# A change to a kernel

A Trainium2 kernel in raw Bass. Each change is traced through the code before it is run; then its result is given, and at the end why.

## The inputs

The reference program's inputs, by name, type and shape:

~~~text
L0_attn_x: float32 [2, 4096, 256]
L0_attn_time_mix_r: float32 [1, 1, 256]
L0_attn_time_mix_k: float32 [1, 1, 256]
L0_attn_time_mix_v: float32 [1, 1, 256]
L0_attn_W_r: float32 [256, 256]
L0_attn_W_k: float32 [256, 256]
L0_attn_W_v: float32 [256, 256]
L0_attn_W_o: float32 [256, 256]
L0_attn_time_decay: float32 [16, 16]
L0_attn_time_first: float32 [16, 16]
L0_attn_ln_gamma: float32 [256]
L0_attn_ln_beta: float32 [256]
L0_ffn_wqkv: float32 [2, 256, 1536]
L0_ffn_q_scale: float32 [2, 64]
L0_ffn_k_scale: float32 [2, 64]
L0_ffn_wo: float32 [2, 512, 256]
L0_ffn_ln_g: float32 [2, 256]
L0_ffn_ln_b: float32 [2, 256]
L0_ffn_w1: float32 [2, 256, 1364]
L0_ffn_b1: float32 [2, 1364]
L0_ffn_w2: float32 [2, 682, 256]
L0_ffn_b2: float32 [2, 256]
~~~

## The kernel

This version passes the check below. Parts that the changes do not touch are left out, as marked.

~~~python
from contextlib import ExitStack
import numpy as np
import concourse.bass as bass
from concourse import mybir
F32 = mybir.dt.float32
F32R = mybir.dt.float32r
ALU = mybir.AluOpType
ACT = mybir.ActivationFunctionType
AX_X = mybir.AxisListType.X
NB = 2
T = 4096
NWIN = T // 128
NG = NB * NWIN
C = 256
CH = 256
NCH = T // CH
HID = 682
TAIL = HID - 5 * 128
LOW = -1.0e38
MASKED = -1.0e30
EPS_W = 1e-8
EPS_LN = 1e-5
VEC = {"mix_r": 0, "mix_k": 2, "mix_v": 4, "decay": 6, "first": 8, "gamma": 10, "beta": 12,
       "lg": 14, "lb": 18, "b1a": 22, "b1g": 34}
NVEC = 46
class Queues:
    def __init__(self, nc, ctx):
        self.nc, self.ctx = nc, ctx
        self.sems, self.count = {}, {}
        self.q = {"pe": [], "act": [], "dve": [], "pool": [], "sp": []}
    def op(self, eng, fn, waits=(), sig=None, by=1):
        mark = None
        if sig is not None:
            if sig not in self.sems:
                self.sems[sig] = self.ctx.enter_context(self.nc.semaphore(sig))
                self.count[sig] = 0
            self.count[sig] += by
            mark = (sig, self.count[sig])
        self.q[eng].append((fn, [w for w in waits if w is not None], sig, by))
        return mark
    def run(self, eng, e):
        seen = {}
        for fn, waits, sig, by in self.q[eng]:
            for s, v in waits:
                if seen.get(s, 0) < v:
                    e.wait_ge(self.sems[s], v)
                    seen[s] = v
            if fn is None:
                continue
            ins = fn(e)
            if sig is not None:
                ins.then_inc(self.sems[sig], by)
def build(nc, x, wrkvo, wqkv, wo, w1, w2, b2, vec, qsk, tab, ident_d, grp_d, mask_d, out):
    ctx = ExitStack()
    with ctx:
        Q = Queues(nc, ctx)
        op = Q.op
        rwkv_d = nc.dram_tensor("rwkv_scratch", (NB, 2, 128, T), F32, kind="Internal").ap()
        x1_d = nc.dram_tensor("x1_scratch", (NB, T, C), F32, kind="Internal").ap()
        y_d = nc.dram_tensor("y_scratch", (NB, T, C), F32, kind="Internal").ap()
        def sb(name, shape, c=ctx, dt=F32):
            return c.enter_context(nc.sbuf_tensor(name, [128] + shape, dt))
        def pair(name, shape):
            return [sb(name + p, shape, dt=F32R) for p in "hl"]
        def weight_scratch(name, shape):
            return [nc.dram_tensor(name + p, tuple([128] + shape), F32, kind="Internal").ap() for p in "hl"]
# ... lines 67 to 70 left out
        PS = ctx.enter_context(nc.psum_tensor("ps", [128, 8, 512], F32))
# ... lines 72 to 74 left out
        WQ = pair("WQ", [2, 1536])
        WO = pair("WO", [4, 256])
# ... lines 77 to 84 left out
        def V(name, i):
            return vecs[:, VEC[name] + i:VEC[name] + i + 1]
        def dma(dst, src, waits, sig):
            return op("sp", lambda e: e.dma_start(dst, src), waits, sig, 16)
# ... lines 89 to 91 left out
        MH = op("pool", lambda e: e.memset(mhalf[:, :], -0.5), [], "mh")
        def inv_sqrt(ap, src, sig):
            w = ap.shape[-1]
            return op("pool", lambda e: e.tensor_tensor(ap, ap, mhalf[:, 0:w], ALU.pow), [src, MH], sig)
        EPSM = op("dve", lambda e: e.memset(epsw[:, :], EPS_W), [], "cst")
        m = op("act", lambda e: e.activation(wdec[:, :], vecs[:, VEC["decay"]:VEC["decay"] + 2], ACT.Exp),
               [LD0], "wdec_e")
        m = op("dve", lambda e: e.tensor_scalar(wdec[:, :], wdec[:, :], -1.0, None, ALU.mult), [m, LD0], "wdec")
        WU = op("dve", lambda e: e.tensor_tensor(wu[:, :], wdec[:, :], vecs[:, VEC["first"]:VEC["first"] + 2],
                                                 ALU.add), [m], "wdec")
        held = [[] for _ in range(8)]
        turn = [0]
        def bank():
            b = turn[0] % 8
            turn[0] += 1
            free, held[b] = held[b], None
            return b, list(free)
        def before(name, n, *rest):
            return M[(name, n, *rest)] if n >= 0 else None
        with ExitStack() as c1:
# ... lines 112 to 118 left out
            sg = sb("sg", [8, 2, CH], c1)
            mS = sb("mS", [4, 2, CH + 1], c1)
            bS = sb("bS", [3, 2, CH + 1], c1)
            aS = sb("aS", [2, 2, CH + 1], c1)
            Bc = sb("Bc", [NB, 2], c1)
            q1 = sb("q1", [2, 2, CH], c1)
            km = sb("km", [2, 2, CH], c1)
            BS = sb("BS", [2, 2, CH], c1)
            q2 = sb("q2", [2, CH], c1)
            f = sb("f", [2, 4, 2, CH], c1)
            n2 = sb("n2", [2, 2, CH], c1)
            num = sb("num", [2, 2, CH], c1)
            den = sb("den", [2, 2, CH], c1)
            rw = sb("rw", [2, 2, CH], c1)
# ... lines 133 to 140 left out
            LDW = dma(Wp1[:, :, :, :].rearrange("p m k n -> p (m k) n"),
                      wrkvo[0:3].rearrange("m (k p) n -> p (m k) n", p=128), [], "ldw")
            for m_, name in enumerate(("mix_r", "mix_k", "mix_v")):
                for c in range(2):
                    w = op("dve", lambda e, m_=m_, c=c, name=name: e.tensor_scalar(
                        Wc[:, m_, c, :], Wp1[:, m_, c, :], V(name, c), None, ALU.mult), [LDW, LD0], "wmix")
                    WMIX = op("dve", lambda e, m_=m_, c=c: e.tensor_tensor(
                        Wp1[:, m_, c, :], Wp1[:, m_, c, :], Wc[:, m_, c, :], ALU.subtract), [w], "wmix")
            op("dve", lambda e: e.memset(xT[:, :, :, 0:1], 0.0), [], "cst")
            op("dve", lambda e: e.memset(mS[:, :, :, 0:1], LOW), [], "cst")
            op("dve", lambda e: e.memset(aS[:, :, :, 0:1], 0.0), [], "cst")
            op("dve", lambda e: e.memset(Bc[:, :, :], 0.0), [], "cst")
            CST = op("dve", lambda e: e.memset(bS[:, :, :, 0:1], LOW), [], "cst")
            M = {}
            chunks = [(b, j) for j in range(NCH) for b in range(NB)]
            N = len(chunks)
            def load_chunk(n):
                b, j = chunks[n]
                M["ldx", n] = dma(xc[:, n % 4, :, :],
                                  x[b, j * CH:(j + 1) * CH, :].rearrange("(w p) c -> p w c", p=128),
                                  [before("xtr", n - 4)], f"ldx{n % 4}")
            def r_stats(n):
                p = n % 2
                for w in range(2):
                    s = op("dve", lambda e, w=w: e.bn_stats(mvs[:, p, w, :], xc[:, n % 4, w, :]),
                           [M["ldx", n], before("xn", n - 2)], "a_st")
                    g = op("dve", lambda e, w=w: e.bn_aggr(mva[:, p, w, :], mvs[:, p, w, :]), [s], "a_ag")
                r = op("dve", lambda e: e.tensor_scalar(rsd[:, p, :], mva[:, p, :, 1], EPS_LN, None, ALU.add),
                       [g], "a_rs")
                M["rsd", n] = inv_sqrt(rsd[:, p, :], r, "a_rq")
            def r_norm(n):
                p = n % 2
                for w in range(2):
                    M["xn", n] = op("dve", lambda e, w=w: e.tensor_scalar(
                        xc[:, n % 4, w, :], xc[:, n % 4, w, :], mva[:, p, w, 0:1], rsd[:, p, w:w + 1],
                        ALU.subtract, ALU.mult), [M["rsd", n]], "xn")
            def r_turn(n):
                p = n % 2
                k, free = bank()
# ... lines 180 to 185 left out
                last = None
                used = before("rkv", n - 2, 2)
                if n >= 2:
                    last = op("act", lambda e: e.activation(xT[:, p, :, 0:1], xT[:, p, :, CH:CH + 1], ACT.Copy),
                              [used, M["xT", n - 2]], "xTc")
                M["xT", n] = op("act", lambda e: e.activation(
                    xT[:, p, :, 1:CH + 1], PS[:, k, :].rearrange("p (c t) -> p c t", c=2), ACT.Copy),
                    [M["xtr", n], last, used, CST], "xT")
                held[k] = [M["xT", n]]
            def r_rkv(n):
                p = n % 2
                for i, (wsel, dst, fn, R, last) in enumerate(((1, kS, ACT.Copy, 6, "q2"), (2, vS, ACT.Copy, 7, "n2"),
                                                              (0, sg, ACT.Sigmoid, 8, "ns"))):
                    k, free = bank()
                    for g in range(2):
                        for c in range(2):
                            for a, W in enumerate((Wp1, Wc)):
                                M["rkv", n, i] = op("pe", lambda e, g=g, c=c, a=a, W=W, k=k, wsel=wsel: e.matmul(
                                    PS[:, k, g * 256:(g + 1) * 256], W[:, wsel, c, g * 128:(g + 1) * 128],
                                    xT[:, p, c, a:a + CH], start=(c + a == 0), stop=(c + a == 2)),
                                    [M["xT", n], WMIX] + free, "rkv" if (g, c, a) == (1, 1, 1) else None)
                    ws = [M["rkv", n, i], before(last, n - R)] + ([before("evv", n - R)] if i == 1 else [])
                    M["ev", n, i] = op("act", lambda e, k=k, dst=dst, fn=fn, R=R: e.activation(
                        dst[:, n % R, :, :], PS[:, k, :].rearrange("p (g t) -> p g t", g=2), fn), ws, "ev")
                    held[k] = [M["ev", n, i]]
            def r_max(n):
                s, p = n % 4, n % 2
                c = None
                if n >= 2:
                    c = op("dve", lambda e: e.tensor_copy(mS[:, s, :, 0:1], mS[:, (n - 2) % 4, :, CH:CH + 1]),
                           [M["msc", n - 2], before("q1", n - 4)], "msc0")
                for g in range(2):
                    M["msc", n] = op("dve", lambda e, g=g: e.tensor_tensor_scan(
                        mS[:, s, g, 1:CH + 1], wdec[:, g:g + 1].broadcast_to([128, CH]), kS[:, n % 6, g, :],
                        mS[:, s, g, 0:1], ALU.add, ALU.max), [M["ev", n, 0], c, WU, CST, before("bS", n - 4)], "msc")
                for g in range(2):
                    M["q1", n] = op("dve", lambda e, g=g: e.scalar_tensor_tensor(
                        out=q1[:, p, g, :], in0=mS[:, s, g, 0:CH], scalar=wdec[:, g:g + 1], in1=mS[:, s, g, 1:CH + 1],
                        op0=ALU.add, op1=ALU.subtract), [M["msc", n], before("bsc", n - 2)], "q1")
                M["km", n] = op("pool", lambda e: e.tensor_tensor(km[:, p, :, :], kS[:, n % 6, :, :],
                                                                  mS[:, s, :, 1:CH + 1], ALU.subtract),
                                [M["msc", n], before("bsc", n - 2)], "km")
            def r_weights(n):
                p = n % 2
                M["ec", n] = op("act", lambda e: e.activation(q1[:, p, :, :], q1[:, p, :, :], ACT.Exp),
                                [M["q1", n]], "ec")
                M["ed", n] = op("act", lambda e: e.activation(km[:, p, :, :], km[:, p, :, :], ACT.Exp),
                                [M["km", n]], "ed")
            def r_sum(n):
                b, p = chunks[n][0], n % 2
                for g in range(2):
                    M["bsc", n] = op("dve", lambda e, g=g: e.tensor_tensor_scan(
                        BS[:, p, g, :], q1[:, p, g, :], km[:, p, g, :], Bc[:, b, g:g + 1], ALU.mult, ALU.add),
                        [M["ec", n], M["ed", n], before("Bc", n - 2), before("bS", n - 2), CST], "bsc")
                M["Bc", n] = op("dve", lambda e: e.tensor_copy(Bc[:, b, :], BS[:, p, :, CH - 1]), [M["bsc", n]], "Bc")
            def r_log(n):
                p, s = n % 2, n % 3
                M["lB", n] = op("act", lambda e: e.activation(BS[:, p, :, :], BS[:, p, :, :], ACT.Ln,
                                                              bias=epsw[:, 0:1]), [M["Bc", n], EPSM], "lB")
                c = None
                if n >= 2:
                    c = op("pool", lambda e: e.tensor_copy(bS[:, s, :, 0:1], bS[:, (n - 2) % 3, :, CH:CH + 1]),
                           [M["bS", n - 2], before("q2", n - 3)], "bSc")
                M["bS", n] = op("pool", lambda e: e.tensor_tensor(bS[:, s, :, 1:CH + 1], mS[:, n % 4, :, 1:CH + 1],
                                                                  BS[:, p, :, :], ALU.add),
                                [M["lB", n], c, before("q2", n - 3), CST], "bS")
            def r_q(n):
                s, p = n % 3, n % 2
                for g in range(2):
                    M["q2", n] = op("dve", lambda e, g=g: e.scalar_tensor_tensor(
                        out=q2[:, g, :], in0=bS[:, s, g, 0:CH], scalar=wdec[:, g:g + 1], in1=kS[:, n % 6, g, :],
                        op0=ALU.add, op1=ALU.subtract), [M["bS", n], before("f", n - 1, 2)], "q2")
                used = [M["q2", n], before("dn", n - 2), before("n1", n - 2)]
                for i, o in ((1, ALU.max), (0, ALU.min)):
                    M["f", n, i] = op("dve", lambda e, i=i, o=o: e.tensor_scalar(f[:, p, i, :, :], q2[:, :, :], 0.0,
                                                                                 None, o), used, "f")
                for i, o in ((3, ALU.max), (2, ALU.min)):
                    for g in range(2):
                        M["f", n, i] = op("dve", lambda e, i=i, g=g, o=o: e.tensor_scalar(
                            f[:, p, i, g, :], q2[:, g, :], wu[:, g:g + 1], 0.0, ALU.subtract, o), used, "f")
            def r_exps(n):
                p = n % 2
                for i, sc_ in ((1, -1.0), (3, -1.0), (0, 1.0), (2, 1.0)):
                    M["xe", n, i] = op("act", lambda e, i=i, sc_=sc_: e.activation(
                        f[:, p, i, :, :], f[:, p, i, :, :], ACT.Exp, scale=sc_), [M["f", n, i]], "xe")
                M["evv", n] = op("pool", lambda e: e.tensor_tensor(f[:, p, 1, :, :], f[:, p, 1, :, :],
                                                                   vS[:, n % 7, :, :], ALU.mult), [M["xe", n, 1]], "evv")
                M["n2", n] = op("pool", lambda e: e.tensor_tensor(n2[:, p, :, :], f[:, p, 3, :, :], vS[:, n % 7, :, :],
                                                                  ALU.mult), [M["xe", n, 3], before("num", n - 2)], "n2")
            def r_acc(n):
                p = n % 2
                c = None
                if n >= 2:
                    c = op("dve", lambda e: e.tensor_copy(aS[:, p, :, 0:1], aS[:, p, :, CH:CH + 1]),
                           [M["asc", n - 2], M["n1", n - 2]], "asc0")
                for g in range(2):
                    M["asc", n] = op("dve", lambda e, g=g: e.tensor_tensor_scan(
                        aS[:, p, g, 1:CH + 1], f[:, p, 0, g, :], f[:, p, 1, g, :], aS[:, p, g, 0:1], ALU.mult, ALU.add),
                        [M["xe", n, 0], M["evv", n], c, CST], "asc")
                M["dn", n] = op("dve", lambda e: e.scalar_tensor_tensor(
                    out=den[:, p, :, :], in0=f[:, p, 2, :, :], scalar=epsw[:, 0:1], in1=f[:, p, 3, :, :],
                    op0=ALU.add, op1=ALU.add), [M["xe", n, 2], M["xe", n, 3], EPSM, before("rw", n - 2)], "dn")
                M["n1", n] = op("dve", lambda e: e.tensor_tensor(num[:, p, :, :], f[:, p, 2, :, :], aS[:, p, :, 0:CH],
                                                                 ALU.mult),
                                [M["xe", n, 2], M["asc", n], before("rw", n - 2)], "n1")
                M["num", n] = op("dve", lambda e: e.tensor_tensor(num[:, p, :, :], num[:, p, :, :], n2[:, p, :, :],
                                                                  ALU.add), [M["n1", n], M["n2", n]], "num")
            def r_logden(n):
                p = n % 2
                M["ld", n] = op("act", lambda e: e.activation(den[:, p, :, :], den[:, p, :, :], ACT.Ln), [M["dn", n]],
                                "ld")
            def r_recip(n):
                p = n % 2
                M["rd", n] = op("act", lambda e: e.activation(den[:, p, :, :], den[:, p, :, :], ACT.Exp, scale=-1.0),
                                [M["ld", n]], "rd")
            def r_gate(n):
                p = n % 2
                M["ns", n] = op("pool", lambda e: e.tensor_tensor(num[:, p, :, :], num[:, p, :, :], sg[:, n % 8, :, :],
                                                                  ALU.mult), [M["num", n], M["ev", n, 2]], "ns")
            def r_out(n):
                b, j = chunks[n]
                p = n % 2
                M["rw", n] = op("dve", lambda e: e.tensor_tensor(rw[:, p, :, :], num[:, p, :, :], den[:, p, :, :],
                                                                 ALU.mult),
                                [M["ns", n], M["rd", n], before("str", n - 2), before("bst", n - 2)], "rw")
                for g in range(2):
                    M["bst", n] = op("dve", lambda e, g=g: e.bn_stats(bst[:, b, g, j, :], rw[:, p, g, :]),
                                     [M["rw", n]], "bst")
                M["str", n] = dma(rwkv_d[b, :, :, j * CH:(j + 1) * CH].rearrange("g p t -> p g t"), rw[:, p, :, :],
                                  [M["rw", n]], f"str{p}")
            def weight_pieces(l):
                w = w1[l].rearrange("(k p) n -> p k n", p=128)
                A, tl = slice(0, 128), slice(0, TAIL)
                ps = [(WQ, lambda t, k=k, o=o: t[:, k, o:o + 768], A, 768,
                       [(A, 0, 768, wqkv[l, k * 128:(k + 1) * 128, o:o + 768], 0)])
                      for k in range(2) for o in (0, 768)]
                ps += [(WO, lambda t, k=k: t[:, k:k + 2, :].rearrange("p k n -> p (k n)"), A, 512,
                        [(A, 0, 512, wo[l, k * 128:(k + 2) * 128, :].rearrange("(k p) n -> p k n", p=128), 2)])
                       for k in (0, 2)]
                for k in range(2):
                    ps.append((W1, lambda t, k=k: t[:, k, 0:640], A, 640, [(A, 0, 640, w[:, k, 0:640], 0)]))
                    ps.append((W1, lambda t, k=k: t[:, k, 640:1386], A, 746,
                               [(A, 0, 640, w[:, k, HID:HID + 640], 0), (A, 640, TAIL, w[:, k, 640:HID], 0),
                                (A, 704, TAIL, w[:, k, HID + 640:2 * HID], 0)]))
                ps += [(W2, lambda t, k=k, m=m: t[:, k:k + m, :].rearrange("p k n -> p (k n)"), A, m * 256,
                        [(A, 0, m * 256, w2[l, k * 128:(k + m) * 128, :].rearrange("(k p) n -> p k n", p=128), m)])
                       for k, m in ((0, 3), (3, 2))]
                ps.append((W2, lambda t: t[0:TAIL + 1, 5, :], slice(0, TAIL + 1), 256,
                           [(tl, 0, 256, w2[l, 640:HID, :], 0), (slice(TAIL, TAIL + 1), 0, 256, b2[l:l + 1, :], 0)]))
                return ps
            half = len(weight_pieces(0))
            LW = {}
            def load_piece(i):
                l, (tiles, view, rows, n, parts) = todo[i]
                used = SPLIT[i - 2] if i >= 2 else None
                zero = None
                if n == 746:
                    zero = op("pool", lambda e: e.memset(raw[:, i % 2, 640 + TAIL:704], 0.0), [used], "w_z")
                for r, c, w, src, k in parts:
                    dst = raw[r, i % 2, c:c + w]
                    m = dma(dst.rearrange("p (k n) -> p k n", k=k) if k else dst, src, [used], f"w_ld{i % 2}")
                LW[i] = [m, zero]
            def split_piece(i):
                l, (tiles, view, rows, n, parts) = todo[i]
                src = raw[rows, i % 2, 0:n]
                ws = LW[i] + ([] if l else [WST])
                h = op("act", lambda e: e.activation(view(tiles[0]), src, ACT.Copy), ws, "w_hi")
                SPLIT.append(op("pool", lambda e: e.tensor_tensor(view(tiles[1]), src, view(tiles[0]).bitcast(F32),
                                                                  ALU.subtract), ws + [h], "w_lo"))
            def store_layer():
                for a in (0, 1):
                    for d, t in ((wq_d, WQ), (wo_d, WO), (w1_d, W1)):
                        dma(d[a], t[a][:, :, :].bitcast(F32), [SPLIT[-1]], "w_st")
                    dma(w2_d[a][:, 0:5, :], W2[a][:, 0:5, :].bitcast(F32), [SPLIT[-1]], "w_st")
                    m = dma(w2_d[a][0:TAIL + 1, 5, :], W2[a][0:TAIL + 1, 5, :].bitcast(F32), [SPLIT[-1]], "w_st")
                return m
            ORDER1 = [(11, r_logden), (7, r_log), (11, r_gate), (12, r_out), (9, r_exps), (5, r_weights),
                      (11, r_recip), (10, r_acc), (8, r_q), (6, r_sum), (4, r_max), (3, r_rkv), (2, r_turn),
                      (1, r_norm), (0, r_stats)]
            todo = [(l, p) for l in (1, 0) for p in weight_pieces(l)]
            split_load = {(1 if i < half else 5) + i: i for i in range(2 * half)}
            SPLIT = []
            WST = None
            load_chunk(0)
            load_chunk(1)
            for t in range(N + 13):
                for d, stage in ORDER1:
                    if 0 <= t - d < N:
                        stage(t - d)
                if t + 2 < N:
                    load_chunk(t + 2)
                if t - 1 in split_load:
                    split_piece(split_load[t - 1])
                    if len(SPLIT) == half:
                        WST = store_layer()
                if t in split_load:
                    load_piece(split_load[t])
            SPLIT_DONE = [SPLIT[-1], WST]
# ... lines 384 to 393 left out
            m = op("dve", lambda e: e.tensor_tensor(gtm[:, :, :, 2], gtm[:, :, :, 1], gtm[:, :, :, 1], ALU.mult),
                   [m], "g2")
            m = op("dve", lambda e: e.tensor_tensor(gtm[:, :, :, 3], gtm[:, :, :, 2], gmv[:, :, :, 1], ALU.add),
                   [m], "g2")
            G3 = op("pe", lambda e: e.matmul(PS[:, 1, 0:4], grp[:, :], gtm[:, :, :, 3].rearrange("p b g -> p (b g)"),
                                             start=True, stop=True), [m], "g1")
            m = op("dve", lambda e: e.tensor_scalar(gsc[:, :, :], PS[:, 1, 0:4].rearrange("p (b g) -> p b g", b=2),
                                                    EPS_LN, None, ALU.add), [G3], "g2")
            m = inv_sqrt(gsc[:, :, :].rearrange("p b g -> p (b g)"), m, "g4")
            for b in range(NB):
# ... lines 404 to 408 left out
            for b in range(NB):
                GN = op("dve", lambda e, b=b: e.tensor_tensor(gsh[:, b, :], vecs[:, VEC["beta"]:VEC["beta"] + 2],
                                                              gtm[:, b, :, 1], ALU.subtract), [m], "g2")
            STORED = [M["str", N - 1], M["str", N - 2]]
        U = 2 * NG
        NY, NV, NX = 9, 5, 7
# ... lines 415 to 444 left out
        PT = sb("PT", [8, 256])
# ... lines 446 to 462 left out
        END = op("dve", lambda e: e.memset(uT[1][0:64, 5, :].bitcast(F32), 0.0), [], "end")
        for eng in ("pe", "act", "pool", "sp"):
            op(eng, None, [END])
        dma(mask[:, :, :], mask_d, [END], "ld2")
        LD2 = dma(qsks[:, :, :], qsk, [END], "ld2")
        M = {}
        def first_win(n):
            return n % NWIN == 0
        def place(n):
            l, g = divmod(n, NG)
            return l, g, g // NWIN, g % NWIN
        def mm3(dst, L, R, start, stop, waits, sig):
            prods = ((0, 0), (1, 0), (0, 1))
            for i, (a, b) in enumerate(prods):
                last = op("pe", lambda e, a=a, b=b, i=i: e.matmul(dst, L(a), R(b), start=start and i == 0,
                                                                  stop=stop and i == 2),
                          waits, sig if i == 2 else None)
            return last
        def high(dst, src, waits, sig):
            return op("act", lambda e: e.activation(dst, src, ACT.Copy), waits, sig)
        def low(dst, src, hi, waits, sig, eng="dve"):
            return op(eng, lambda e: e.tensor_tensor(dst, src, hi.bitcast(F32), ALU.subtract), waits, sig)
        WREADY = {}
        def loads(n):
            l, g, b, w = place(n)
            rows = slice(w * 128, (w + 1) * 128)
            if l == 0:
                M["lrk", n] = dma(rk[:, n % 2, :, :], rwkv_d[b, :, :, rows].rearrange("g p t -> p g t"),
                                  [before("nT", n - 2)] + STORED, f"lrk{n % 2}")
        def load_x(n):
            l, g, b, w = place(n)
            if l == 0:
                M["lxi", n] = dma(xin[:, n % 2, :], x[b, w * 128:(w + 1) * 128, :], [before("x1", n - 2)],
                                  f"lxi{n % 2}")
        def load_y(n):
            l, g, b, w = place(n)
            rows = slice(w * 128, (w + 1) * 128)
            if l:
                M["y", n] = dma(y[:, n % NY, :], y_d[b, rows, :], [M["x2", n - NY], M["sty", g]], f"ly{n % 4}")
        def load_tab(n):
            l, g, b, w = place(n)
            rows = slice(w * 128, (w + 1) * 128)
            M["ltb", n] = dma(tb[:, n % 2, :], tab[rows, :], [before("rt", n - 2)], f"ltb{n % 2}")
        def load_x1(n):
            l, g, b, w = place(n)
            if l:
                M["lx1", n] = dma(x1i[:, n % 2, :], x1_d[b, w * 128:(w + 1) * 128, :],
                                  [M["stx", g], M["os", n - 2] if g >= 2 else None], f"lx1{n % 2}")
        def pre_norm(n):
            l, g, b, w = place(n)
            if l:
                return
            for c in range(2):
                M["nT", n] = op("pool", lambda e, c=c: e.tensor_scalar(
                    nT[:, c, :], rk[:, n % 2, c, :], gsc[:, b, c:c + 1], gsh[:, b, c:c + 1], ALU.mult, ALU.add),
                    [M["lrk", n], before("p0", n - 1), GN], "nT")
        def pre_mm(n):
            l, g, b, w = place(n)
            if l:
# ... lines 522 to 535 left out
            M["r0", n] = inv_sqrt(r0[:, :], a, "r0")
        def pre_y(n):
            if n < NG:
                M["y", n] = M["y0", n] = op("dve", lambda e: e.tensor_scalar(
                    y[:, n % NY, :], x1[:, n % 2, :], mv0[:, 0:1], r0[:, 0:1], ALU.subtract, ALU.mult),
                    [M["r0", n], before("x2", n - NY)], "y0")
        def a_rt(n):
            l = n // NG
            M["rt", n] = op("pool", lambda e: e.tensor_tensor(rt[:, n % 2, :], tb[:, n % 2, :], qsks[:, l, :],
                                                              ALU.mult),
                            [M["ltb", n], LD2, before("rope", n - 2, 0)], "rt")
        def a_hT(n):
            k, free = bank()
            for c in range(2):
# ... lines 550 to 564 left out
            M["hT", n] = c0 + [h, lo]
        def a_qkv(n, i):
            l = n // NG
            k, free = bank()
            M["qb", n, i] = k
            for c in range(2):
                M["p2", n, i] = mm3(PS[:, k, :], lambda a, c=c: hT[a][:, c, 1 - c:129 - c],
                                    lambda a, c=c: WQ[a][:, c, i * 512:(i + 1) * 512], c == 0, c == 1,
                                    M["hT", n] + free + [WREADY.get(("q", l))], "p2" if c else None)
        def a_square(n, i):
            k = M["qb", n, i]
            M["sq", n, i] = op("act", lambda e: e.activation(sq[:, i * 512:(i + 1) * 512], PS[:, k, :], ACT.Square),
                               [M["p2", n, i], before("ss", n - 1)], "sq")
        def a_rope(n, i):
            k = M["qb", n, i]
            X = PS[:, k, :].rearrange("p (h d) -> p h d", h=8)
            A = Ar[:, i * 512:(i + 1) * 512].rearrange("p (h d) -> p h d", h=8)
            B = Br[:, i * 512:(i + 1) * 512].rearrange("p (h d) -> p h d", h=8)
# ... lines 583 to 590 left out
            held[k] = [M["rope", n, i]]
        def a_v(n):
            k = M["qb", n, 2]
            src = PS[:, k, :].rearrange("p (h d) -> p h d", h=8)
            s = n % NV
            used = before("p6", n - NV + 1, 1)
            M["v", n] = high(vv[:, s, :, :], src, [M["p2", n, 2], used], "v")
            held[k] = [M["v", n]]
        def a_sums(n):
            M["ss", n] = op("dve", lambda e: e.tensor_reduce(
                ss[:, :], sq[:, :].rearrange("p (h d) -> p h d", h=16), AX_X, ALU.add),
                [M["sq", n, 0], M["sq", n, 1]], "ss")
            M["rsm", n] = op("dve", lambda e: e.tensor_scalar(rs[:, n % 2, :], ss[:, :], 1e-24, None, ALU.max),
                             [M["ss", n], before("kn", n - 2), before("sc", n - 2)], "rsm")
        def a_rot(n):
            for i, name in ((1, "kr"), (0, "qr")):
                r = slice(i * 512, (i + 1) * 512)
                M[name, n] = op("pool", lambda e, r=r: e.tensor_tensor(Ar[:, r], Ar[:, r], Br[:, r], ALU.add),
                                [M["rope", n, i]], name)
        def a_scale(n):
            M["rs", n] = inv_sqrt(rs[:, n % 2, :], M["rsm", n], "rs")
            A = Ar[:, 512:1024].rearrange("p (h d) -> p h d", h=8)
            M["kn", n] = op("pool", lambda e: e.tensor_tensor(
                A, A, rs[:, n % 2, 8:16].unsqueeze(2).broadcast_to([128, 8, 64]), ALU.mult),
                [M["kr", n], M["rs", n]], "kn")
            M["sc", n] = op("pool", lambda e: e.tensor_scalar(sc[:, n % 4, :], rs[:, n % 2, 0:8], 8.0, None, ALU.mult),
                            [M["rs", n], before("ex", n - 4, 1)], "sc")
        def a_qkT(n, i):
            k, free = bank()
            for c in range(4):
# ... lines 621 to 629 left out
            M["qkT", n, i] = lo
        def a_stack(n, i):
            lo_, hi_ = slice(0, 64), slice(64, 128)
            done = []
            for par, own, other in ((0, lo_, hi_), (1, hi_, lo_)):
                for a, rows in enumerate((own, other)):
                    src = kh if i else qT[a]
                    dst = kk[rows, n % 2, par, :, :] if i else qq[rows, par, :, :]
                    m = dma(dst.bitcast(F32), src[own, :, :].bitcast(F32), [M["qkT", n, i], before("p4", n - 1, 1)],
                            f"stk{i}{n % 2}")
                    done.append(m)
            M["kqd" if i else "qqd", n] = done[-1:]
        def cols(n):
            return (n % 2 * 128, n % 2 * 128 + 128) if first_win(n) else (0, 256)
        def b_scores(n, q):
            c0, c1 = cols(n)
            ks = [bank(), bank()]
# ... lines 647 to 667 left out
            M["nb", n, q] = op("dve", lambda e: e.scalar_tensor_tensor(
                out=nb[:, r], in0=mx[:, r], scalar=-1.0, in1=sc[:, n % 4, r], op0=ALU.mult, op1=ALU.mult),
                [m, M["sc", n], before("ex", n - 1, q)], "nb")
        def b_exp(n, q):
            c0, c1 = cols(n)
            for h in range(4 * q, 4 * q + 4):
                M["ex", n, q] = M["exh", n, h] = op("act", lambda e, h=h: e.activation(
                    Sm[:, h, c0:c1], Sm[:, h, c0:c1], ACT.Exp, bias=nb[:, h:h + 1], scale=sc[:, n % 4, h:h + 1],
                    accum_out=sm[:, n % 2, h:h + 1]), [M["nb", n, q], before("ro", n - 2, q)], "ex")
        def b_turn(n, j):
            c0, c1 = cols(n)
            k, free = bank()
            for i in range(2):
                for c in range(c0, c1, 128):
                    M["p5", n, j] = op("pe", lambda e, i=i, c=c: e.transpose(
                        PS[:, k, i * 256 + c:i * 256 + c + 128], Sm[:, 2 * j + i, c:c + 128], ident[:, :]),
                        [M["exh", n, 2 * j + 1]] + free, "p5" if i and c + 128 == c1 else None)
            used = before("p6", n - 1, j // 2)
            src = PS[:, k, :].rearrange("p (h j) -> p h j", h=2)[:, :, c0:c1]
            M["PT", n, j] = high(PT[:, 2 * j:2 * j + 2, c0:c1], src, [M["p5", n, j], used], "pt")
            held[k] = [M["PT", n, j]]
        def b_pv(n, q):
# ... lines 690 to 699 left out
            O = PS[:, k, 0:256].rearrange("p (h d) -> p h d", h=4)
# ... lines 701 to 706 left out
            held[k] = [M["on", n, q]]
        def c_oT(n):
            k, free = bank()
            for c in range(4):
                M["p7", n] = op("pe", lambda e, c=c: e.transpose(
                    PS[:, k, c * 128:(c + 1) * 128], oS[:, 2 * c:2 * c + 2, :].rearrange("p h d -> p (h d)"),
                    ident[:, :]), [M["on", n, 0], M["on", n, 1]] + free, "p7" if c == 3 else None)
            d = [oT[a][:, :, :].rearrange("p c t -> p (c t)") for a in (0, 1)]
            h = high(d[0], PS[:, k, :], [M["p7", n], before("p8", n - 1)], "oTh")
            M["oT", n] = low(d[1], PS[:, k, :], d[0], [h, before("p8", n - 1)], "oTl")
            held[k] = [M["oT", n]]
        def c_wo(n):
            l = n // NG
            k, free = bank()
            for c in range(4):
                M["p8", n] = mm3(PS[:, k, 0:256], lambda a, c=c: oT[a][:, c, :], lambda a, c=c: WO[a][:, c, :],
                                 c == 0, c == 3, [M["oT", n], WREADY.get(("o", l))] + free, "p8" if c == 3 else None)
            M["x2", n] = op("dve", lambda e: e.tensor_tensor(x2[:, n % NX, :], PS[:, k, 0:256], y[:, n % NY, :],
                                                             ALU.add),
                            [M["p8", n], M["y", n], before("x3", n - NX), before("h2", n - NX + 1)], "x2")
            held[k] = [M["x2", n]]
        def c_shift(n):
            s = n % 3
            ws = [M["x2", n], before("z", n - 3)]
            if first_win(n):
                if n:
                    ws.append(op("dve", lambda e: e.memset(h2[0:1, s, :], 0.0), [before("z", n - 3)], "h2z"))
            else:
                dma(h2[0:1, s, :], x2[127:128, (n - 1) % NX, 128:256], ws, f"h2{s}")
            M["h2", n] = dma(h2[1:128, s, :], x2[0:127, n % NX, 128:256], ws, f"h2{s}")
        def c_stats(n):
            a0 = op("dve", lambda e: e.bn_stats(st1[:, 0:6], x2[:, n % NX, 0:128]), [M["x2", n]], "ls")
            a = op("dve", lambda e: e.bn_stats(st1[:, 6:12], h2[:, n % 3, :]), [M["h2", n]], "ls")
            a = op("dve", lambda e: e.bn_aggr(mv1[:, n % 2, :], st1[:, :]), [a0, a, before("z", n - 2)], "ls")
            a = op("dve", lambda e: e.tensor_scalar(r1[:, n % 2, :], mv1[:, n % 2, 1:2], EPS_LN, None, ALU.add), [a], "ls")
            M["r1", n] = inv_sqrt(r1[:, n % 2, :], a, "r1")
        def c_z(n):
            used = before("p10", n - 2)
            op("dve", lambda e: e.tensor_scalar(z[:, n % 2, 0:128], x2[:, n % NX, 0:128], mv1[:, n % 2, 0:1], r1[:, n % 2, 0:1],
                                                ALU.subtract, ALU.mult), [M["r1", n], M["h2", n], used])
            M["z", n] = op("dve", lambda e: e.tensor_scalar(z[:, n % 2, 128:256], h2[:, n % 3, :], mv1[:, n % 2, 0:1], r1[:, n % 2, 0:1],
                                                            ALU.subtract, ALU.mult), [M["r1", n], used], "z")
        def c_zT(n):
            l = n // NG
            k, free = bank()
# ... lines 752 to 759 left out
            held[k] = [m]
            used = before("p11", n // 2 - 1, 2)
            half = slice(n % 2 * 128, n % 2 * 128 + 128)
            h = high(zT[0][:, :, half], zf[:, n % 2, :, :], [m, used], "zTh")
            M["zT", n] = low(zT[1][:, :, half], zf[:, n % 2, :, :], zT[0][:, :, half], [h, used], "zTl", "pool")
        def c_mlp(m, part):
            l = 2 * m // NG
            kg, fg = bank()
# ... lines 768 to 776 left out
            for k, free, o, wcol, w in prods:
                for c in range(2):
                    done = mm3(PS[0:w, k, o * 256:o * 256 + 256],
                               lambda a, c=c, wcol=wcol, w=w: W1[a][:, c, wcol:wcol + w], lambda a, c=c: zT[a][:, c, :],
                               c == 0, c == 1, [M["zT", 2 * m], M["zT", 2 * m + 1], WREADY.get(("1", l))] + free,
                               "p11" if c else None)
                M["p11", m, part] = done
# ... lines 784 to 792 left out
            for j in glus:
# ... lines 794 to 798 left out
                M["glu", m, part] = op("dve", lambda e, s=s, w=w, gl=gl, bi=bi, j=j: e.scalar_tensor_tensor(
                    out=Gl[0:w, j % 4, :], in0=s, scalar=bi, in1=gl, op0=ALU.add, op1=ALU.mult),
                    [M["p11", m, part], M["gl", m, j]], "glu")
            held[kg] = [M["glu", m, part], M["gl", m, glus[-1]]]
            held[ka] = [M["glu", m, part]]
        def c_u(m, part):
            used = before("p12", 2 * m - 1)
            A = slice(0, 128)
            for r, j, g in (((A, slice(2 * part, 2 * part + 2), slice(2 * part, 2 * part + 2)),) if part < 2 else
                            ((A, slice(4, 5), slice(0, 1)), (slice(0, TAIL), slice(5, 6), slice(1, 2)))):
                h = high(uT[0][r, j, :], Gl[r, g, :], [M["glu", m, part], used], "uh")
                M["u", m, part] = low(uT[1][r, j, :], Gl[r, g, :], uT[0][r, j, :], [h, used], "ul", "pool")
        def c_w2(n):
            l, g, b, w = place(n)
            k, free = bank()
            for j in range(6):
                kk = 128 if j < 5 else TAIL + 1
                M["p12", n] = mm3(PS[:, k, 0:256], lambda a, j=j, kk=kk: uT[a][0:kk, j, n % 2 * 128:n % 2 * 128 + 128],
                                  lambda a, j=j, kk=kk: W2[a][0:kk, j, :], j == 0, j == 5,
                                  [M["u", n // 2, 0], M["u", n // 2, 1], M["u", n // 2, 2], WREADY.get(("2", l))] + free, "p12" if j == 5 else None)
            a = M["x3", n] = op("dve", lambda e: e.tensor_tensor(os_[:, n % 2, :], PS[:, k, 0:256], x2[:, n % NX, :],
                                                                 ALU.add),
                                [M["p12", n], before("sto", n - 2)], "x3")
            held[k] = [a]
            rows = slice(w * 128, (w + 1) * 128)
            if l == 0:
                M["sto", n] = M["sty", g] = dma(y_d[b, rows, :], os_[:, n % 2, :], [a], f"sto{n % 2}")
                return
            a = M["os", n] = op("pool", lambda e: e.tensor_tensor(os_[:, n % 2, :], os_[:, n % 2, :],
                                                                  x1i[:, n % 2, :], ALU.add),
                                [a, M["lx1", n]], "os")
            M["sto", n] = dma(out[b, rows, :], os_[:, n % 2, :], [a], f"sto{n % 2}")
        def reload(key, pairs, last):
            for dst, src in pairs:
                WREADY[key, 1] = dma(dst.bitcast(F32), src, [last, SPLIT_DONE[-1]], "w_re" + key)
        def at_switch(fn):
            return lambda n: fn(n) if n == NG - 1 else None
        re_q = at_switch(lambda n: reload("q", [(WQ[a][:, :, :], wq_d[a]) for a in (0, 1)], M["p2", n, 2]))
        re_o = at_switch(lambda n: reload("o", [(WO[a][:, :, :], wo_d[a]) for a in (0, 1)], M["p8", n]))
        re_1 = at_switch(lambda n: reload("1", [(W1[a][:, :, :], w1_d[a]) for a in (0, 1)], M["p11", n // 2, 2]))
        re_2 = at_switch(lambda n: reload("2", [(W2[a][r, j, :], w2_d[a][r, j, :]) for a in (0, 1) for r, j in (
            (slice(0, 128), slice(0, 5)), (slice(0, TAIL + 1), slice(5, 6)))], M["p12", n]))
        def pairs(stage, which):
            return lambda n, *rest: stage(n // 2 if which is None else n - 1 + which, *rest) if n % 2 else None
        def parity(stage, odd):
            return lambda n, *rest: stage(n, *rest) if n % 2 == odd else None
        ORDER = [
            (12, c_z), (11, c_stats), (5, a_scale),
            (10, c_wo), (10, re_o), (10, c_shift), (9, c_oT), (7, b_exp, 1), (13, parity(c_zT, 1)), (8, b_pv, 0),
            (14, pairs(c_mlp, None), 0), (15, pairs(c_w2, 0)),
            (7, b_turn, 0), (7, b_turn, 1), (14, pairs(c_u, None), 0), (8, b_pv, 1),
            (14, pairs(c_mlp, None), 1), (15, pairs(c_w2, 1)), (15, re_2),
            (7, b_turn, 2), (7, b_turn, 3), (14, pairs(c_u, None), 1), (14, pairs(c_mlp, None), 2), (14, re_1),
            (6, b_scores, 0), (4, a_qkv, 1), (4, a_square, 1), (6, b_scores, 1), (14, pairs(c_u, None), 2),
            (5, a_qkT, 1), (4, a_rope, 1), (4, a_qkv, 0), (4, a_square, 0), (5, a_qkT, 0), (5, a_stack, 1), (5, a_stack, 0), (4, a_rope, 0),
            (4, a_qkv, 2), (4, re_q), (4, a_v), (6, b_exp, 0), (4, a_sums), (4, a_rot),
            (3, a_rt), (2, pre_y), (3, a_hT), (13, parity(c_zT, 0)), (1, pre_mm), (0, pre_norm), (0, load_x),
            (14, load_x1), (1, load_tab), (1, load_y)]
        loads(0)
        for t in range(U + 16):
            if t + 1 < U:
                loads(t + 1)
            for d, stage, *rest in ORDER:
                if 0 <= t - d < U:
                    stage(t - d, *rest)
        op("sp", None, [M["sto", U - 1], M["sto", U - 2], M["stx", NG - 1], M["stx", NG - 2]])
        block = ctx.enter_context(nc.Block())
        @block.sync
        def _(e):
            Q.run("sp", e)
        @block.tensor
        def _(e):
            Q.run("pe", e)
        @block.scalar
        def _(e):
            Q.run("act", e)
        @block.vector
        def _(e):
            Q.run("dve", e)
        @block.gpsimd
        def _(e):
            Q.run("pool", e)
def constants():
    f = np.float32
# ... lines 883 to 903 left out
def kernel(**inputs):
# ... lines 905 to 909 left out
    def per_partition(v):
        return v.reshape(-1, 128).T
# ... lines 912 to 934 left out
    args = {k: nc.dram_tensor(k, v.shape, _mybir.dt.from_np(v.dtype), kind="ExternalInput").ap()
            for k, v in arrays.items()}
    o = nc.dram_tensor("out_dram", (NB, T, C), _mybir.dt.float32, kind="ExternalOutput").ap()
# ... lines 938 to 941 left out
~~~

## The check

Each version is built for the chip and then run in the instruction-level simulator with its race detector on. The run must end, and the outputs must be finite and agree with the reference within bounds. A version can fail by a data race, a semaphore race, a deadlock, NaN or inf, wrong values, a read of memory that it has not written, or a refusal by the build. The simulator fills memory that was never written with NaN and refuses most reads of bytes that still belong to an earlier tile.

## Change 1, to the kernel above

~~~diff
--- before.py
+++ after.py
@@ -208,12 +208,19 @@
                     M["ev", n, i] = op("act", lambda e, k=k, dst=dst, fn=fn, R=R: e.activation(
                         dst[:, n % R, :, :], PS[:, k, :].rearrange("p (g t) -> p g t", g=2), fn), ws, "ev")
                     held[k] = [M["ev", n, i]]
+            def r_carry_max(n):
+                if n >= 2:
+                    M["msc0", n] = op("pool", lambda e: e.tensor_copy(mS[:, n % 4, :, 0:1],
+                                                                      mS[:, (n - 2) % 4, :, CH:CH + 1]),
+                                      [M["msc", n - 2], before("q1", n - 4)], "msc0")
+            def r_carry_acc(n):
+                p = n % 2
+                if n >= 2:
+                    M["asc0", n] = op("pool", lambda e: e.tensor_copy(aS[:, p, :, 0:1], aS[:, p, :, CH:CH + 1]),
+                                      [M["asc", n - 2], M["n1", n - 2]], "asc0")
             def r_max(n):
                 s, p = n % 4, n % 2
-                c = None
-                if n >= 2:
-                    c = op("dve", lambda e: e.tensor_copy(mS[:, s, :, 0:1], mS[:, (n - 2) % 4, :, CH:CH + 1]),
-                           [M["msc", n - 2], before("q1", n - 4)], "msc0")
+                c = M.get(("msc0", n))
                 for g in range(2):
                     M["msc", n] = op("dve", lambda e, g=g: e.tensor_tensor_scan(
                         mS[:, s, g, 1:CH + 1], wdec[:, g:g + 1].broadcast_to([128, CH]), kS[:, n % 6, g, :],
@@ -255,7 +262,7 @@
                     M["q2", n] = op("dve", lambda e, g=g: e.scalar_tensor_tensor(
                         out=q2[:, g, :], in0=bS[:, s, g, 0:CH], scalar=wdec[:, g:g + 1], in1=kS[:, n % 6, g, :],
                         op0=ALU.add, op1=ALU.subtract), [M["bS", n], before("f", n - 1, 2)], "q2")
-                used = [M["q2", n], before("dn", n - 2), before("n1", n - 2)]
+                used = [M["q2", n], before("dn", n - 2), before("n1", n - 2), before("n2", n - 2)]
                 for i, o in ((1, ALU.max), (0, ALU.min)):
                     M["f", n, i] = op("dve", lambda e, i=i, o=o: e.tensor_scalar(f[:, p, i, :, :], q2[:, :, :], 0.0,
                                                                                  None, o), used, "f")
@@ -274,10 +281,7 @@
                                                                   ALU.mult), [M["xe", n, 3], before("num", n - 2)], "n2")
             def r_acc(n):
                 p = n % 2
-                c = None
-                if n >= 2:
-                    c = op("dve", lambda e: e.tensor_copy(aS[:, p, :, 0:1], aS[:, p, :, CH:CH + 1]),
-                           [M["asc", n - 2], M["n1", n - 2]], "asc0")
+                c = M.get(("asc0", n))
                 for g in range(2):
                     M["asc", n] = op("dve", lambda e, g=g: e.tensor_tensor_scan(
                         aS[:, p, g, 1:CH + 1], f[:, p, 0, g, :], f[:, p, 1, g, :], aS[:, p, g, 0:1], ALU.mult, ALU.add),
@@ -288,8 +292,6 @@
                 M["n1", n] = op("dve", lambda e: e.tensor_tensor(num[:, p, :, :], f[:, p, 2, :, :], aS[:, p, :, 0:CH],
                                                                  ALU.mult),
                                 [M["xe", n, 2], M["asc", n], before("rw", n - 2)], "n1")
-                M["num", n] = op("dve", lambda e: e.tensor_tensor(num[:, p, :, :], num[:, p, :, :], n2[:, p, :, :],
-                                                                  ALU.add), [M["n1", n], M["n2", n]], "num")
             def r_logden(n):
                 p = n % 2
                 M["ld", n] = op("act", lambda e: e.activation(den[:, p, :, :], den[:, p, :, :], ACT.Ln), [M["dn", n]],
@@ -300,6 +302,8 @@
                                 [M["ld", n]], "rd")
             def r_gate(n):
                 p = n % 2
+                M["num", n] = op("pool", lambda e: e.tensor_tensor(num[:, p, :, :], num[:, p, :, :], n2[:, p, :, :],
+                                                                   ALU.add), [M["n1", n], M["n2", n]], "num")
                 M["ns", n] = op("pool", lambda e: e.tensor_tensor(num[:, p, :, :], num[:, p, :, :], sg[:, n % 8, :, :],
                                                                   ALU.mult), [M["num", n], M["ev", n, 2]], "ns")
             def r_out(n):
@@ -359,9 +363,9 @@
                     dma(w2_d[a][:, 0:5, :], W2[a][:, 0:5, :].bitcast(F32), [SPLIT[-1]], "w_st")
                     m = dma(w2_d[a][0:TAIL + 1, 5, :], W2[a][0:TAIL + 1, 5, :].bitcast(F32), [SPLIT[-1]], "w_st")
                 return m
-            ORDER1 = [(11, r_logden), (7, r_log), (11, r_gate), (12, r_out), (9, r_exps), (5, r_weights),
-                      (11, r_recip), (10, r_acc), (8, r_q), (6, r_sum), (4, r_max), (3, r_rkv), (2, r_turn),
-                      (1, r_norm), (0, r_stats)]
+            ORDER1 = [(4, r_carry_max), (10, r_carry_acc), (11, r_logden), (7, r_log), (11, r_gate), (12, r_out),
+                      (9, r_exps), (5, r_weights), (11, r_recip), (10, r_acc), (8, r_q), (6, r_sum), (4, r_max),
+                      (2, r_turn), (3, r_rkv), (1, r_norm), (0, r_stats)]
             todo = [(l, p) for l in (1, 0) for p in weight_pieces(l)]
             split_load = {(1 if i < half else 5) + i: i for i in range(2 * half)}
             SPLIT = []
@@ -843,21 +847,24 @@
         def parity(stage, odd):
             return lambda n, *rest: stage(n, *rest) if n % 2 == odd else None
         ORDER = [
-            (12, c_z), (11, c_stats), (5, a_scale),
-            (10, c_wo), (10, re_o), (10, c_shift), (9, c_oT), (7, b_exp, 1), (13, parity(c_zT, 1)), (8, b_pv, 0),
-            (14, pairs(c_mlp, None), 0), (15, pairs(c_w2, 0)),
-            (7, b_turn, 0), (7, b_turn, 1), (14, pairs(c_u, None), 0), (8, b_pv, 1),
-            (14, pairs(c_mlp, None), 1), (15, pairs(c_w2, 1)), (15, re_2),
-            (7, b_turn, 2), (7, b_turn, 3), (14, pairs(c_u, None), 1), (14, pairs(c_mlp, None), 2), (14, re_1),
-            (6, b_scores, 0), (4, a_qkv, 1), (4, a_square, 1), (6, b_scores, 1), (14, pairs(c_u, None), 2),
-            (5, a_qkT, 1), (4, a_rope, 1), (4, a_qkv, 0), (4, a_square, 0), (5, a_qkT, 0), (5, a_stack, 1), (5, a_stack, 0), (4, a_rope, 0),
-            (4, a_qkv, 2), (4, re_q), (4, a_v), (6, b_exp, 0), (4, a_sums), (4, a_rot),
-            (3, a_rt), (2, pre_y), (3, a_hT), (13, parity(c_zT, 0)), (1, pre_mm), (0, pre_norm), (0, load_x),
-            (14, load_x1), (1, load_tab), (1, load_y)]
+            (0, pre_norm), (1, pre_y),
+            (10, c_z), (9, c_stats), (3, a_scale),
+            (8, c_wo), (8, re_o), (8, c_shift), (7, c_oT), (5, b_exp, 1), (11, parity(c_zT, 1)), (6, b_pv, 0),
+            (12, pairs(c_mlp, None), 0), (13, pairs(c_w2, 0)),
+            (5, b_turn, 0), (5, b_turn, 1), (12, pairs(c_u, None), 0), (6, b_pv, 1),
+            (12, pairs(c_mlp, None), 1), (13, pairs(c_w2, 1)), (13, re_2),
+            (5, b_turn, 2), (5, b_turn, 3), (12, pairs(c_u, None), 1), (12, pairs(c_mlp, None), 2), (12, re_1),
+            (4, b_scores, 0), (2, a_qkv, 1), (2, a_square, 1), (4, b_scores, 1), (12, pairs(c_u, None), 2),
+            (3, a_qkT, 1), (2, a_rope, 1), (2, a_qkv, 0), (2, a_square, 0), (3, a_qkT, 0), (3, a_stack, 1), (3, a_stack, 0), (2, a_rope, 0),
+            (2, a_qkv, 2), (2, re_q), (2, a_v), (4, b_exp, 0), (2, a_sums), (2, a_rot),
+            (1, a_rt), (1, a_hT), (11, parity(c_zT, 0)), (0, pre_mm),
+            (12, load_x1), (0, load_tab), (0, load_y)]
         loads(0)
-        for t in range(U + 16):
+        load_x(0)
+        for t in range(U + 14):
             if t + 1 < U:
                 loads(t + 1)
+                load_x(t + 1)
             for d, stage, *rest in ORDER:
                 if 0 <= t - d < U:
                     stage(t - d, *rest)
~~~

### Trace

1. The diff, in order.
 - Hunk 1: `r_carry_max` and `r_carry_acc` are new. The copies into column 0 of `mS` and `aS` move from the dve to the pool queue, with semaphores `msc0` and `asc0`.
 - Hunk 2: `r_q` gains the wait `before("n2", n - 2)` ahead of its writes to `f`.
 - Hunks 3 to 5: `r_acc` fetches the carry with `M.get`. The `num += n2` add moves to pool, inside `r_gate`.
 - Hunk 6: `ORDER1` puts the carries first and `r_turn` before `r_rkv`.
 - Hunk 7: `ORDER` shortens most depths by 2. `pre_norm` and `pre_y` go first, `pre_mm` is at depth 0, `a_hT` and `a_rt` at 1, `load_tab` and `load_y` at 0. `load_x` is called with t+1, and the loop runs `U + 14` trips.

2. Carry of `mS`: does every trip find its marks? `r_carry_max(n)` is traced at t=n+4. `M["msc", n-2]` came at t=n+2 and `q1` of n-4 at t=n. For n=0 and 1 nothing is copied, `M.get` gives None, and the scan reads LOW under `CST`. For n=2 the pool write to slot 2 column 0 follows the DVE memset, since `msc(0)` waited `CST` on the same semaphore that counts all those memsets. In a middle trip, n=10, slot 2 was last read at column 0 by `msc(6)` and `q1(6)`. The copy waits on `q1(6)`, which itself waited on `msc(6)`.

3. Can column CH of slot (n-2)%4 be overwritten while pool still reads it? The next writer is `msc(n+2)`. `msc(n)` already waited on `msc0(n)`, because `c` is in its wait list, and it precedes `msc(n+2)` on the DVE, which also waits on `msc0(n+2)`. The overwrite of `mS` columns 1..CH against the read by `q1(n-4)` used to be closed on DVE; it is now reached through `c`, whose producer waited on `q1(n-4)`. Pool readers `km` and `bS` of the same slot are covered by `before("bS", n - 4)`.

4. Carry of `aS`: `r_carry_acc(n)` at t=n+10 uses `asc(n-2)` and `n1(n-2)`, both traced at t=n+8. It reads column CH and writes column 0 of one slot. The last reader of column 0 is `n1(n-2)`, which is waited for. `asc(n)` waits on `c`, so its write of column CH follows the pool read. The operands are SBUF fp32 with shape [128,2,1], the form of the existing pool copy `bSc`; PSUM is not touched.

5. Moved `num`: its DVE wait on `n2` used to protect `f[:, p, 3]`, which pool reads. Is that protection lost? `r_q(n)` runs at t=n+8, `n2(n-2)` was traced at t=n+7, and the new `before("n2", n - 2)` takes its place. `evv(n-2)` on `f[:, p, 1]` is waited for by `asc(n-2)`, and `n1(n-2)` waits for that.

6. Does `n2(n)` still find `before("num", n - 2)`? `r_exps(n)` is at t=n+9 and `r_gate(n-2)` is at the same t. `(11, r_gate)` stands before `(9, r_exps)` in `ORDER1`, so the key exists. The `num` buffer runs `n1(n)` on DVE, add on pool with waits `n1` and `n2`, `ns` waiting `num`, then `rw` waiting `ns`. The following `n1(n+2)` waits on `rw(n)`. The Trainium skill (GPSIMD Engine Reference) warns that consecutive Pool instructions are no barrier between cores; here each dependent pair carries a semaphore wait and stays in its own partitions.

7. `r_turn` before `r_rkv`: at trip t, `r_turn(t-2)` needs `rkv` of t-4, traced at t-1. It writes slot (t-2)%2, while `r_rkv(t-3)` reads the other slot. Both set `held[k]` before the stage ends, apart from lines left out in `r_turn`, so no later `bank()` meets None. The xT copies still wait on `used` and `CST`.

8. Phase boundary: `END` is a DVE memset whose waits are empty, so DVE must have waited for all last pool reads. `num(N-1)` and `ns(N-1)` precede `rw(N-1)`, and the last carries precede `msc` and `asc` of N-1. Nothing new is left open on pool.

9. Phase 2 loads. At trip t, `loads(t+1)` wants `nT(t-1)` and `load_x(t+1)` wants `x1(t-1)`; `pre_norm` and `pre_mm` at depth 0 traced both in trip t-1. Window 0 is loaded before the loop. On `lxi{n%2}` the increment of n-2 was consumed by the `x1(n-2)` chain; the exact reader is left out in `pre_mm`.

10. Pre stages. `pre_norm(n)` needs `p0(n-1)`, traced in trip n-1. `pre_mm(n)` follows in the same trip. `pre_y(n)` at t=n+1 reads single buffers `mv0` and `r0`. Would `pre_mm(n+1)` overwrite them first? It is traced at t=n+1 too, but near the end of the list, while `pre_y` is second, so a wait on `y0(n)` can exist, as in the old order. The lines of `pre_mm` that hold it are left out.

11. `y` slots: `pre_y(n)` at n+1 and `load_y(n)` at n need `x2(n-9)`, traced at t=n-9+8=n-1. For n=64, `x2(55)` came at t=63, and `sty` of 0 at t=14. `a_hT(n)` at t=n+1 finds `y(n)` in both layers, since `pre_y` is at the front for layer 0 and `load_y(n)` was traced at t=n for layer 1.

12. Can two DMAs on one `ly{n%4}` overlap? `load_y(n+4)` is issued at t=n+4. Earlier in that trip sp waits for `qkT(n+1)` in `a_stack`, which lies behind `hT` of n+1 and n, hence behind `y(n)`. The exact chain in `a_hT` and `a_qkT` is left out, but it is one window stronger than before, when trip n+5 waited for `qkT(n)`.

13. Tables: `load_tab(n)` at t=n needs `rt(n-2)`, traced t=n-1. `a_rt(n)` at n+1 finds `ltb(n)`, and `rope(n-2,0)` was traced at t=n.

14. Other stages shift evenly. `load_x1(n)` at n+12 needs `os(n-2)`; for even n that is traced at n-2+14=n+12 in `pairs(c_w2, 0)`, earlier in the list. `re_q` at t=65 precedes `a_qkv(64)` at t=66. `x3(n-7)` is traced by n+7, before `c_wo(n)` at n+8. The last `c_w2` runs at t=U+12, inside `range(U + 14)`.

15. Deadlock: every wait names a mark already made, and each queue holds its ops in trace order, so no cycle can form. Each moved signal name belongs to pool alone, so no counter has two incrementing engines. Bank requests keep their relative order in phase 2.

16. Weighing: no fault is met in printed lines. The riskiest new access is the pool read of `f[:, p, 3]` and `n2` with `num` gone from DVE, closed by `before("n2", n - 2)` in `r_q`. The remaining doubt is in the hidden waits of `pre_mm` and `a_hT` under shorter distances. The forecast is a pass.

Verdict before the run: it passes the check (chance of passing: 88 in 100).

### Result

The version passed the check.

## Why change 1 passed

A near version failed with a data race:

~~~text
RaceCondition: Single-core race (core 0)
WRITE(f) without proper synchronization with prior op READ(f) which is Pool instruction #38, but this WRITE is only synchronized with Pool instructions through #37.
Prior Instruction I-51694 :  PL TensorTensor wait:S[xe]>=2 out=[dt.float32@n2_set:[[1024, 128], [1, 512]]] in=[dt.float32@f_set+1536:[[4096, 128], [1, 512]], dt.float32@vS_set:[[3584, 128], [1, 512]]] op=AluOpType.mult  update:S[n2]++1
[cut]
~~~

From that version to this one:

~~~diff
--- before.py
+++ after.py
@@ -263,5 +263,5 @@
                         out=q2[:, g, :], in0=bS[:, s, g, 0:CH], scalar=wdec[:, g:g + 1], in1=kS[:, n % 6, g, :],
                         op0=ALU.add, op1=ALU.subtract), [M["bS", n], before("f", n - 1, 2)], "q2")
-                used = [M["q2", n], before("dn", n - 2), before("n1", n - 2)]
+                used = [M["q2", n], before("dn", n - 2), before("n1", n - 2), before("n2", n - 2)]
                 for i, o in ((1, ALU.max), (0, ALU.min)):
                     M["f", n, i] = op("dve", lambda e, i=i, o=o: e.tensor_scalar(f[:, p, i, :, :], q2[:, :, :], 0.0,
@@ -858,5 +858,5 @@
             (3, a_qkT, 1), (2, a_rope, 1), (2, a_qkv, 0), (2, a_square, 0), (3, a_qkT, 0), (3, a_stack, 1), (3, a_stack, 0), (2, a_rope, 0),
             (2, a_qkv, 2), (2, re_q), (2, a_v), (4, b_exp, 0), (2, a_sums), (2, a_rot),
-            (1, a_rt), (1, a_hT), (11, parity(c_zT, 0)), (0, pre_mm), (0, load_x),
+            (1, a_rt), (1, a_hT), (11, parity(c_zT, 0)), (0, pre_mm),
             (12, load_x1), (0, load_tab), (0, load_y)]
         loads(0)
~~~

It could most easily have broken at `f[:, p, 3, :, :]`. `r_exps(n)` reads it on Pool for `n2`, and `r_q(n + 2)` rewrites it on DVE.

In the kernel before the change, `num` ran on DVE in `r_acc` with `[M["n1", n], M["n2", n]]`. At one t, `ORDER1` puts `(10, r_acc)` before `(8, r_q)`, so DVE had waited for `n2(n - 2)` before `r_q(n)` wrote `f`. The change moves `num` to Pool at depth 11 and takes that wait off DVE. What remains, `dn` and `n1`, reaches Pool through the waits of `asc(n - 2)`. For n = 2 and 3 no `asc0(n - 2)` exists, and the latest Pool mark among them is `evv(n - 2)`, which stands just before `n2(n - 2)`. From n = 4 on, `asc(n - 2)` also waits for `asc0(n - 2)`, which stands after `n2(n - 2)` on the Pool queue, so the gap is at the first two chunks.

The line that holds is `before("n2", n - 2)` in `used`. Its mark is made at t = n + 7, and `r_q(n)` is traced at n + 8.

The near version lacks it. Its message names the Pool multiply that reads `f_set+1536` (3 × 512, so p = 0 and i = 3), waits `xe >= 2` and updates `n2`: this is `n2(0)`, #38. DVE was ordered through #37, likely `evv(0)`. The write is likely `r_q(2)`, i = 3.

The rule comes from the message: a write needs a wait that covers the earlier read on another engine. The near version's extra `(0, load_x)` is not in the message; its effect is not run.

On a chip. No chip run of this version is shown, and a pass in the simulator leaves that open.

The trace in hindsight. The forecast was right. Step 5 decided it: it names the lost DVE wait on `n2`, the slice `f[:, p, 3]` and the wait that replaces it, with n + 7 against n + 8 correct.

Step 15, "Bank requests keep their relative order in phase 2", holds for stage order within a trip, but not across windows. `a_hT` and `pre_mm` were at depths 3 and 1 and are now at 1 and 0, so `a_hT(0)` now comes before `pre_mm(1)`. Whether `pre_mm` requests a bank is left out.

Steps 7, 9, 10 and 12 rest partly on left-out lines of `r_turn`, `pre_mm`, `a_hT` and `a_qkT`. The pass settles those doubts for the checker only.

To carry over. When an instruction moves from one engine to another, list the waits it carried and check which later writes on the old engine relied on them, here the rewrite of the double-buffered `f` after a Pool read.
